# A change to a kernel

A Trainium2 kernel in Tile for eight cores. Each change is traced through the code before it is run; then its result is given, and at the end why.

## The inputs

From the reference program:

~~~python
kernel_name = 'mk_adj_resnorm_d1_adj_r2_b74223'
_drawn_inputs = setup_float32
def setup_float32(seed: int=0):
    np.random.seed(seed)
    _w = jnp.asarray
    def _rec_inputs():
        import jax
        import jax.numpy as jnp
        _gk = jax.random.key(0)
        x = -0.000125 + 0.9999 * jax.random.normal(jax.random.fold_in(_gk, 1), (16, 512, 512), jnp.float32)
        _a = jax.random.bernoulli(jax.random.fold_in(_gk, 2), 0.0078125, (16, 512, 512))
        _a = jnp.logical_or(_a, jnp.swapaxes(_a, -1, -2))
        _a = jnp.logical_or(_a, jnp.eye(512, dtype=bool))
        _af = _a.astype(jnp.float32)
        _af = _af * jax.random.uniform(jax.random.fold_in(_gk, 3), (16, 512, 512), jnp.float32, 0.05, 0.999994)
        adj = _af
        return (x, adj)
    x, adj = _rec_inputs()
    def _L0_gnn_setup():
        import jax, jax.numpy as jnp
        import numpy as np
        B, N, H, E = (64, 256, 512, 4)
        BN_EPS = 1e-05
        key = jax.random.key(0)
        ks = jax.random.split(key, 6)
        x = jax.random.normal(ks[0], (B, N, H), dtype=jnp.float32)
        adj = jax.random.uniform(ks[1], (B, N, N), dtype=jnp.float32)
        stdv = 1.0 / np.sqrt(H)
        expert_w = jax.random.uniform(ks[2], (E, H, H), minval=-stdv, maxval=stdv, dtype=jnp.float32)
        r_std = 1.0 / np.sqrt(H)
        router_w = jax.random.uniform(ks[3], (H, E), minval=-r_std, maxval=r_std, dtype=jnp.float32)
        router_b = jax.random.uniform(ks[4], (E,), minval=-r_std, maxval=r_std, dtype=jnp.float32)
        bn_gamma = jnp.ones((E, H), dtype=jnp.float32)
        bn_beta = jnp.zeros((E, H), dtype=jnp.float32)
        return {'x': x, 'adj': adj, 'router_w': router_w, 'router_b': router_b, 'expert_w': expert_w, 'bn_gamma': bn_gamma, 'bn_beta': bn_beta}
    _L0_gnn_all = _L0_gnn_setup()
    _L0_gnn_in = {k: v for k, v in _L0_gnn_all.items() if k in ('router_w', 'router_b', 'expert_w', 'bn_gamma', 'bn_beta')}
    del _L0_gnn_all
    return {'x': x, 'adj': adj, 'L0_gnn_router_w': _L0_gnn_in['router_w'], 'L0_gnn_router_b': _L0_gnn_in['router_b'], 'L0_gnn_expert_w': _L0_gnn_in['expert_w'], 'L0_gnn_bn_gamma': _L0_gnn_in['bn_gamma'], 'L0_gnn_bn_beta': _L0_gnn_in['bn_beta']}
def setup_float32(seed=0):
    import zlib
    import numpy as np
    out = dict(_drawn_inputs(seed))
    spreads = {'L0_gnn_bn_gamma': (1.0, 0.2), 'L0_gnn_bn_beta': (0.0, 0.1)}
    factors = {}
    for name, (base, spread) in spreads.items():
        noise = np.random.default_rng([zlib.crc32(name.encode()), seed]).standard_normal(out[name].shape)
        drawn = base * np.exp(spread * noise) if base else spread * noise
        out[name] = jnp.asarray(drawn.astype(out[name].dtype))
    for name, factor in factors.items():
        out[name] = (out[name] * factor).astype(out[name].dtype)
    return out
def setup_inputs():
    return {k: jnp.asarray(v).astype(jnp.bfloat16) for k, v in setup_float32(0).items()}
~~~

## The kernel

This version passes the check below.

~~~python
import contextlib
import numpy as np
from concourse import bass, mybir
from concourse.libnrt import PhysicalAddress, get_dma_mask_from_physical, logical_to_physical_core_id
BF = mybir.dt.bfloat16
F32 = mybir.dt.float32
U32 = mybir.dt.uint32
AF = mybir.ActivationFunctionType
ALU = mybir.AluOpType
AX = mybir.AxisListType
ET = mybir.EngineType
EPS = 1e-5
MSGS = [(0, 0, 1), (0, 1, 1), (0, 2, 1), (0, 3, 1), (1, 0, 2), (1, 2, 2)]
NMSG = len(MSGS)
NEAR, FAR = (1, 4, 5), (2, 3, 6, 7)
SEMS = [(0, (r,)) for r in NEAR + FAR] + [(1, NEAR)] + [(1, (r,)) for r in FAR] + [(i, g) for i in range(2, NMSG) for g in (NEAR, FAR)]
NSEM = 3 + len(SEMS)
SPLIT = ((0, 0), (0, 1))
WARM = (512, 512, 512, 256)
LAST = ((0, 192), (192, 384), (384, 512))
ROWS = 7 + len(LAST)
ACT_KC = 3
SUB_KC = (0, 1, 2)
def _sem(i, r):
    return 3 + next(k for k, (m, g) in enumerate(SEMS) if m == i and r in g)
def input_shard_spec():
    s = (("core_a", "core_b", "hbm"), None, None)
    return {"x": s, "adj": s}
def _consts():
    c = np.zeros((128, 160), np.float32)
    c[:, 0:128] = np.eye(128, dtype=np.float32)
    for p in range(128):
        row = min(p % ROWS, 7)
        for j in range(2):
            c[p, 128 + j * 4 + row % 4] = 1.0
        c[p, 144] = row // 4
        c[p, 145:149] = range(4)
    return c
def kernel(tc, ins, outs):
    nc = tc.nc
    out = outs[0]
    x_d, adj_d = ins["x"], ins["adj"]
    rw_d, rb_d = ins["L0_gnn_router_w"], ins["L0_gnn_router_b"]
    w_d, gam_d, bet_d = ins["L0_gnn_expert_w"], ins["L0_gnn_bn_gamma"], ins["L0_gnn_bn_beta"]
    cst_d = nc.inline_tensor(_consts(), name="gnn_consts")
    out_v = out.rearrange("b (p t) k -> p b t k", t=4)
    x_v = x_d.rearrange("b (p t) h -> b p t h", t=4)
    adj_v = adj_d.rearrange("b (p t) m -> b p t m", t=4)
    w_v = w_d.rearrange("e (c p) k -> p e c k", p=128)
    with contextlib.ExitStack() as es:
        sb = es.enter_context(tc.sbuf_pool(name="sb", bufs=1))
        ps_mm = es.enter_context(tc.psum_pool(name="psmm", bufs=6))
        ps_s = es.enter_context(tc.psum_pool(name="pss", bufs=2))
        def T(shape, dt, name):
            return sb.tile(shape, dt, name=name)
        adj = [T([128, 4, 512], BF, f"adj{b}") for b in range(2)]
        x = [T([128, 4, 512], BF, f"x{b}") for b in range(2)]
        adjT = [T([128, 4, 512], BF, f"adjT{b}") for b in range(2)]
        PT = [T([128, 4, 512], BF, f"PT{b}") for b in range(2)]
        W = [T([128, 4, 512], BF, f"W{b}") for b in range(2)]
        oT = [T([128, 4, 512], BF, "oT0")]
        yT = [T([128, 4, 512], BF, f"yT{b}") for b in range(2)]
        yo = [T([128, n, 512], BF, f"yo{i}") for i, (_, _, n) in enumerate(MSGS)]
        rx = [[T([128, n, 512], BF, f"rx{r}_{i}") for i, (_, _, n) in enumerate(MSGS)] for r in range(1, 8)]
        cst = T([128, 160], F32, "cst")
        ident = cst[:, 0:128]
        identb = T([128, 128], BF, "identb")
        onesb = T([128, 512], BF, "onesb")
        ones = T([128, 128], F32, "ones")
        eps = T([128, 1], F32, "eps")
        warm = T([128, 1], F32, "warm")
        rw = T([128, 4, 4], BF, "rw")
        rwf = T([128, 4, 4], F32, "rwf")
        prod = [T([128, 5, 4], F32, f"prod{b}") for b in range(2)]
        rb = T([1, 4], BF, "rb")
        gb = T([128, 2, 4, 4], BF, "gb")
        gbs = T([128, 2, 2, 4, 4], F32, "gbs")
        gbT = T([128, 2, 2, 4], F32, "gbT")
        s8 = [T([128, 8], F32, f"s8_{b}") for b in range(2)]
        mx8 = [T([128, 8], F32, f"mx8_{b}") for b in range(2)]
        idx8 = [T([128, 8], U32, f"idx8_{b}") for b in range(2)]
        idf = T([128, 2], F32, "idf")
        idd = T([ROWS, 1], F32, "idd")
        oh = T([128, 2, 4], F32, "oh")
        pts = [T([128, 4], F32, f"pts{b}") for b in range(2)]
        ptb = [T([128, 4, 2], BF, f"ptb{b}") for b in range(2)]
        st1 = T([128, ROWS], F32, "st1")
        st2 = T([128, ROWS], F32, "st2")
        pay0 = T([ROWS, 1], F32, "pay0")
        pay1 = T([ROWS, 128], F32, "pay1")
        pay2 = T([ROWS, 128], F32, "pay2")
        recv0 = T([8 * ROWS, 1], F32, "recv0")
        recv1 = T([8 * ROWS, 128], F32, "recv1")
        recv2 = T([8 * ROWS, 128], F32, "recv2")
        sel = T([8 * ROWS, 2, 4], BF, "sel")
        sels = T([8 * ROWS, 2, 4], F32, "sels")
        cnt = T([128, 2], F32, "cnt")
        rc = T([128, 2], F32, "rc")
        mean = T([128, 2, 4], F32, "mean")
        m2 = T([128, 2, 4], F32, "m2")
        rs = T([128, 2, 4], F32, "rs")
        betb = T([128, 2, 4], BF, "betb")
        nbeta = T([128, 2, 4], F32, "nbeta")
        junk = T([128, 512], BF, "junk")
        oG = [T([128, 4, 512], BF, f"oG{b}") for b in range(2)]
        nmg = T([128, 2, 4], F32, "nmg")
        shared = [recv0[:], recv1[:], recv2[:]] + [t[:] for r in rx for t in r]
        with tc.collective(replica_groups=[list(range(8))], shared_outs=shared, sems=NSEM + 1) as cc:
            with tc.manual_schedule(engines={ET.PE, ET.DVE, ET.Activation}):
                for t in range(4):
                    nc.sync.dma_start(out=adj[0][:, t:t + 1, :], in_=adj_v[0, :, t:t + 1, :])
                for s0, ns in ((0, 1), (1, 1), (2, 2)):
                    nc.sync.dma_start(out=x[0][:, s0:s0 + ns, :], in_=x_v[0, :, s0:s0 + ns, :])
                nc.sync.dma_start(out=rb[:], in_=rb_d[:].unsqueeze(0))
                nc.sync.dma_start(out=rw[:], in_=rw_d.rearrange("(c p) e -> p c e", p=128))
                nc.sync.dma_start(out=adj[1][:], in_=adj_v[1])
                nc.sync.dma_start(out=x[1][:], in_=x_v[1])
                for g, src in enumerate((gam_d, bet_d)):
                    nc.sync.dma_start(out=gb[:, g, :, :], in_=src.rearrange("e (c p) -> p e c", p=128))
                nc.gpsimd.memset(identb[:], 0.0)
                nc.gpsimd.affine_select(out=identb[:], in_=identb[:], compare_op=ALU.not_equal, fill=1.0, base=0, pattern=[[-1, 128]], channel_multiplier=1)
                nc.gpsimd.dma_start(out=cst[:], in_=cst_d[:, :])
                nc.vector.memset(onesb[:], 1.0)
                nc.vector.memset(eps[:], EPS)
                nc.vector.memset(ones[:], 1.0)
                nc.vector.memset(st1[:, 8:ROWS], 0.0)
                for b in range(2):
                    nc.vector.memset(s8[b][:], -3.0e38)
                    nc.vector.memset(prod[b][:, 4, :], 0.0)
                nc.scalar.activation(warm[:], eps[:], AF.Abs_reciprocal_sqrt)
                wps = ps_s.tile([128, 512], F32, name="wps", tag="s")
                for n in WARM:
                    nc.tensor.matmul(wps[:, 0:n], lhsT=onesb[:, 0:128], rhs=onesb[:, 0:n], start=True, stop=True)
                def transposes(b):
                    for t in range(4):
                        pt = ps_mm.tile([128, 4, 128], BF, name="pt", tag="mm")
                        for s in range(4):
                            nc.tensor.transpose(pt[:, s, :], adj[b][:, t, s:512:4], identb[:])
                        if b == 1 and t == 0:
                            route(0)
                        if t % 2 == 1:
                            nc.vector.tensor_copy(adjT[b][:, :, t * 128:(t + 1) * 128], pt[:])
                        else:
                            nc.scalar.copy(adjT[b][:, :, t * 128:(t + 1) * 128], pt[:])
                def colsum(b):
                    cs = ps_s.tile([128, 4], F32, name="cs", tag="s")
                    for hc in range(4):
                        for s in range(4):
                            nc.tensor.matmul(cs[:, hc:hc + 1], lhsT=x[b][:, s, hc * 128:(hc + 1) * 128], rhs=onesb[:, 0:1], start=(s == 0), stop=(s == 3))
                    nc.vector.tensor_tensor(prod[b][:, 0:4, :], rwf[:], cs[:].unsqueeze(2).broadcast_to([128, 4, 4]), op=ALU.mult)
                def route(b):
                    sc = ps_s.tile([128, 20], F32, name="sc", tag="s")
                    nc.tensor.matmul(sc[:], lhsT=ones[:], rhs=prod[b][:].rearrange("p c e -> p (c e)"), start=True, stop=True)
                    nc.vector.tensor_reduce(s8[b][:, 0:4], sc[:].rearrange("p (c e) -> p e c", c=5), axis=AX.X, op=ALU.add)
                    nc.vector.max(mx8[b][:], s8[b][:])
                    nc.vector.max_index(idx8[b][:], mx8[b][:], s8[b][:])
                    e = nc.sync.value_load(idx8[b][0:1, 0:1], min_val=0, max_val=3)
                    nc.sync.dma_start(out=W[b][:], in_=w_v[:, bass.ds(e, 1), :, :].rearrange("p o c k -> p (o c) k"))
                    nc.vector.tensor_copy(idf[:, b:b + 1], idx8[b][:, 0:1])
                def pmm(b, ps, hc, s):
                    nc.tensor.matmul(ps[:], lhsT=x[b][:, s, hc * 128:(hc + 1) * 128], rhs=adjT[b][:, s, :], start=(s == 0), stop=(s == 3))
                def evac_p(b, hc, ps):
                    if hc % 2 == 0:
                        nc.vector.tensor_scalar(PT[b][:, hc, :], ps[:], 1.0, 0.0, op0=ALU.mult, op1=ALU.add, accum_out=pts[b][:, hc:hc + 1])
                    else:
                        nc.scalar.activation(PT[b][:, hc, :], ps[:], AF.Identity, accum_out=pts[b][:, hc:hc + 1])
                def split_sums(b):
                    nc.vector.tensor_copy(ptb[b][:, :, 0], pts[b][:])
                    nc.vector.tensor_tensor(ptb[b][:, :, 1], pts[b][:], ptb[b][:, :, 0], op=ALU.subtract)
                def out_sums(b):
                    sm = ps_s.tile([128, 4, 2], F32, name="sm", tag="s")
                    for kc in range(4):
                        for hc in range(4):
                            nc.tensor.matmul(sm[:, kc, :], lhsT=W[b][:, hc, kc * 128:(kc + 1) * 128], rhs=ptb[b][:, hc, :], start=(hc == 0), stop=(hc == 3))
                    nc.vector.tensor_reduce(st1[:, 4 * b:4 * b + 4], sm[:], axis=AX.X, op=ALU.add)
                def square(ps, row, n0, n1):
                    nc.scalar.activation(junk[:, n0:n1], ps[:], AF.Square, accum_out=st2[:, row:row + 1])
                def omm(b, kc, n0, n1, row=None, sq=True):
                    row = 4 * b + kc if row is None else row
                    ps = ps_mm.tile([128, n1 - n0], F32, name="mm", tag="mm")
                    for hc in range(4):
                        nc.tensor.matmul(ps[:], lhsT=W[b][:, hc, kc * 128:(kc + 1) * 128], rhs=PT[b][:, hc, n0:n1], start=(hc == 0), stop=(hc == 3))
                    if sq:
                        square(ps, row, n0, n1)
                    return ps
                def centred(b, kc, n0, n1, src, eng=None):
                    (eng or nc.vector).tensor_scalar(oG[b][:, kc, n0:n1], src[:], mean[:, b, kc:kc + 1], gbT[:, 0, b, kc:kc + 1], op0=ALU.subtract, op1=ALU.mult)
                transposes(0)
                nc.vector.tensor_scalar(rwf[:], rw[:], 1.0 / 512.0, None, op0=ALU.mult)
                for b in range(2):
                    nc.vector.tensor_copy(prod[b][0:1, 4, :], rb[:])
                p0 = [ps_mm.tile([128, 512], F32, name="mm", tag="mm") for _ in range(4)]
                for n0 in (0, 256):
                    for s in range(2):
                        for hc in range(4):
                            nc.tensor.matmul(p0[hc][:, n0:n0 + 256], lhsT=x[0][:, s, hc * 128:(hc + 1) * 128], rhs=adjT[0][:, s, n0:n0 + 256], start=(s == 0 and n0 == 0), stop=False)
                for hc in range(4):
                    for s in range(2, 4):
                        pmm(0, p0[hc], hc, s)
                    if hc == 1:
                        colsum(0)
                    if hc == 2:
                        transposes(1)
                    evac_p(0, hc, p0[hc])
                colsum(1)
                for hc in range(4):
                    ps = ps_mm.tile([128, 512], F32, name="mm", tag="mm")
                    for s in range(4):
                        pmm(1, ps, hc, s)
                    if hc == 0:
                        route(1)
                    evac_p(1, hc, ps)
                nc.vector.tensor_tensor(oh[:], cst[:, 145:149].unsqueeze(1).broadcast_to([128, 2, 4]), idf[:].unsqueeze(2).broadcast_to([128, 2, 4]), op=ALU.is_equal)
                nc.vector.tensor_tensor(idd[:], idf[0:ROWS, 1:2], idf[0:ROWS, 0:1], op=ALU.subtract)
                nc.vector.scalar_tensor_tensor(pay0[:], idd[:], cst[0:ROWS, 144:145], idf[0:ROWS, 0:1], op0=ALU.mult, op1=ALU.add)
                inc = cc.remote_dma_broadcast_einops(recv0[:], pay0[:], remote_sem=cc.sems[0], local_sem=cc.sems[NSEM], repeat="R p c -> S (R p) c")
                cc.wait_inc(cc.sems[0], inc, acquire=[recv0[:]])
                for g in range(2):
                    nc.vector.tensor_tensor(gbs[:, g], gb[:, g].unsqueeze(1).broadcast_to([128, 2, 4, 4]), oh[:].unsqueeze(3).broadcast_to([128, 2, 4, 4]), op=ALU.mult)
                    nc.vector.tensor_reduce(gbT[:, g, :, :], gbs[:, g].rearrange("p j e c -> p j c e"), axis=AX.X, op=ALU.add)
                split_sums(1)
                def raw(kc):
                    ps = omm(0, kc, 0, 512, sq=False)
                    nc.vector.tensor_scalar(oT[0][:, kc, :], ps[:], 1.0, 0.0, op0=ALU.mult, op1=ALU.add, accum_out=st1[:, kc:kc + 1])
                    square(ps, kc, 0, 512)
                raw(0)
                nc.vector.scalar_tensor_tensor(sel[:], idf[0:8 * ROWS, :].unsqueeze(2).broadcast_to([8 * ROWS, 2, 4]), recv0[:], cst[0:8 * ROWS, 128:136].rearrange("p (j w) -> p j w", j=2), op0=ALU.is_equal, op1=ALU.mult)
                raw(1)
                nc.vector.tensor_copy(betb[:], gbT[:, 1, :, :])
                nc.vector.tensor_scalar(nbeta[:], gbT[:, 1, :, :], -1.0, None, op0=ALU.mult)
                raw(2)
                cps = ps_s.tile([128, 2], F32, name="cps", tag="s")
                nc.tensor.matmul(cps[:], lhsT=onesb[0:8 * ROWS, 0:128], rhs=sel[:, :, 0], start=True, stop=True)
                nc.vector.tensor_scalar(cnt[:], cps[:], 512.0, 1.0, op0=ALU.mult, op1=ALU.max)
                nc.vector.reciprocal(rc[:], cnt[:])
                nc.vector.tensor_tensor(sels[:], sel[:], rc[0:8 * ROWS, :].unsqueeze(2).broadcast_to([8 * ROWS, 2, 4]), op=ALU.mult)
                out_sums(1)
                raw(3)
                late = [(1, 0, 0, 512, omm(1, 0, 0, 512))]
                tp = ps_s.tile([ROWS, 128], F32, name="tp", tag="s")
                nc.tensor.transpose(tp[:], st1[:], ident)
                nc.vector.tensor_copy(pay1[:], tp[:])
                inc = cc.remote_dma_broadcast_einops(recv1[:], pay1[:], remote_sem=cc.sems[1], local_sem=cc.sems[NSEM], repeat="R p c -> S (R p) c")
                cc.wait_inc(cc.sems[1], inc, acquire=[recv1[:]])
                late.append((1, 1, 0, 512, omm(1, 1, 0, 512)))
                o12 = omm(1, 2, 0, 512)
                q1 = ps_s.tile([128, 2, 4], F32, name="q1", tag="s")
                nc.tensor.matmul(q1[:].rearrange("p j w -> p (j w)"), lhsT=recv1[:], rhs=sels[:].rearrange("p j w -> p (j w)"), start=True, stop=True)
                nc.vector.tensor_copy(mean[:], q1[:])
                nc.vector.scalar_tensor_tensor(m2[:], mean[:], -1.0, mean[:], op0=ALU.mult, op1=ALU.mult)
                nc.vector.scalar_tensor_tensor(nmg[:], mean[:], -1.0, gbT[:, 0, :, :], op0=ALU.mult, op1=ALU.mult)
                centred(0, 2, 0, 256, oT[0][:, 2, 0:256], nc.gpsimd)
                for a in late:
                    centred(*a)
                o13 = [omm(1, 3, n0, n1, 7 + i) for i, (n0, n1) in enumerate(LAST)]
                tiles = [(b, t) for b in range(2) for t in range(4)]
                z = {}
                def halves(ap):
                    return [ap.rearrange("p (c k) -> p c k", c=4)[:, 0:4:3, :], ap[:, 128:384].rearrange("p (c k) -> p c k", c=2)]
                def z_start(bt):
                    xt = x[bt[0]][:, bt[1], :]
                    if bt in SPLIT:
                        z[bt] = [ps_mm.tile([128, 2, 128], F32, name="mm", tag="mm") for _ in range(2)]
                        for zt, xh in zip(z[bt], halves(xt)):
                            nc.tensor.matmul(zt[:], lhsT=identb[:], rhs=xh, start=True, stop=False)
                    else:
                        z[bt] = [ps_mm.tile([128, 512], F32, name="mm", tag="mm")]
                        nc.tensor.matmul(z[bt][0][:], lhsT=identb[:], rhs=xt, start=True, stop=False)
                    for kc in SUB_KC:
                        nc.tensor.matmul(zs(bt, kc), lhsT=betb[:, bt[0], kc:kc + 1].broadcast_to([128, 128]), rhs=identb[:], start=False, stop=False)
                def zs(bt, kc):
                    if len(z[bt]) == 2:
                        return z[bt][kc in (1, 2)][:, kc // 2, :]
                    return z[bt][0][:, kc * 128:(kc + 1) * 128]
                tp2 = ps_s.tile([ROWS, 128], F32, name="tp2", tag="s")
                nc.tensor.transpose(tp2[:], st2[:], ident)
                z_start(tiles[0])
                nc.scalar.copy(pay2[:], tp2[:])
                inc = cc.remote_dma_broadcast_einops(recv2[:], pay2[:], remote_sem=cc.sems[2], local_sem=cc.sems[NSEM], repeat="R p c -> S (R p) c")
                cc.wait_inc(cc.sems[2], inc, acquire=[recv2[:]])
                cc.wait_inc(cc.sems[NSEM], 3 * nc.gpsimd.remote_dma_broadcast_local_sem_inc, acquire_for_writing=[pay0[:], pay1[:], pay2[:]], block_collective=True)
                for kc in (0, 3, 1):
                    centred(0, kc, 0, 512, oT[0][:, kc, :])
                centred(0, 2, 256, 512, oT[0][:, 2, 256:512])
                def centred_act(b, kc, n0, n1, src):
                    nc.scalar.activation(oG[b][:, kc, n0:n1], src[:], AF.Identity, bias=nmg[:, b, kc:kc + 1], scale=gbT[:, 0, b, kc:kc + 1])
                for (n0, n1), ps in zip(LAST, o13):
                    centred_act(1, 3, n0, n1, ps)
                q2 = ps_s.tile([128, 2, 4], F32, name="q2", tag="s")
                nc.tensor.matmul(q2[:].rearrange("p j w -> p (j w)"), lhsT=ident, rhs=m2[:].rearrange("p j w -> p (j w)"), start=True, stop=False)
                nc.tensor.matmul(q2[:].rearrange("p j w -> p (j w)"), lhsT=recv2[:], rhs=sels[:].rearrange("p j w -> p (j w)"), start=False, stop=True)
                nc.scalar.activation(rs[:], q2[:], AF.Abs_reciprocal_sqrt, bias=eps[:])
                z_start(tiles[1])
                z_start(tiles[2])
                def relu(b, n0, n1, kcs, eng=None):
                    for kc in kcs:
                        if kc == ACT_KC:
                            nc.scalar.activation(yT[b][:, kc, n0:n1], oG[b][:, kc, n0:n1], AF.Relu, bias=gbT[:, 1, b, kc:kc + 1], scale=rs[:, b, kc:kc + 1])
                        else:
                            (eng or nc.vector).tensor_scalar(yT[b][:, kc, n0:n1], oG[b][:, kc, n0:n1], rs[:, b, kc:kc + 1], nbeta[:, b, kc:kc + 1], op0=ALU.mult, op1=ALU.max)
                sm_ = {bt: [T([128, k], F32, f"{n}{bt[0]}{bt[1]}") for n, k in (("bs", 12), ("mv", 2), ("r", 1), ("nm", 1))] for bt in tiles}
                def tile_mm(bt):
                    b, t = bt
                    n = len(z[bt])
                    last = (3, 2) if n == 2 else (2,)
                    for kc in (0, 3, 1, 2):
                        nc.tensor.matmul(zs(bt, kc), lhsT=yT[b][:, kc, t * 128:(t + 1) * 128], rhs=identb[:], start=False, stop=(kc in last))
                def more(k):
                    z_start(tiles[k])
                def stats_part(bt, h):
                    bs = sm_[bt][0]
                    zt = z[bt][h]
                    nc.vector.bn_stats(bs[:, 6 * h:6 * h + 6], zt[:].rearrange("p c k -> p (c k)") if bt in SPLIT else zt[:])
                def stats_end(bt):
                    bs, mv, r_, nm = sm_[bt]
                    nc.vector.bn_aggr(mv[:], bs[:, 0:6 * len(z[bt])])
                    nc.scalar.activation(r_[:], mv[:, 1:2], AF.Abs_reciprocal_sqrt, bias=eps[:])
                def tile_out(bt):
                    bs, mv, r_, nm = sm_[bt]
                    i, u = next((i, bt[1] - t0) for i, (b, t0, n) in enumerate(MSGS) if b == bt[0] and t0 <= bt[1] < t0 + n)
                    nc.vector.scalar_tensor_tensor(nm[:], mv[:, 0:1], -1.0, r_[:], op0=ALU.mult, op1=ALU.mult)
                    if len(z[bt]) == 2:
                        ya, yb = halves(yo[i][:, u, :])
                        za, zb = z[bt]
                        nc.scalar.activation(ya, za[:], AF.Identity, bias=nm[:], scale=r_[:])
                        nc.vector.tensor_scalar(yb, zb[:], mv[:, 0:1], r_[:], op0=ALU.subtract, op1=ALU.mult)
                    else:
                        nc.scalar.activation(yo[i][:, u, :], z[bt][0][:], AF.Identity, bias=nm[:], scale=r_[:])
                relu(0, 0, 128, (3, 0, 1, 2))
                relu(0, 128, 256, (2,), nc.gpsimd)
                relu(0, 256, 512, (2,), nc.gpsimd)
                tile_mm((0, 0))
                relu(0, 128, 256, (3,))
                centred_act(1, 2, 0, 512, o12)
                stats_part((0, 0), 0)
                stats_part((0, 0), 1)
                stats_end((0, 0))
                relu(0, 128, 256, (0, 1))
                tile_mm((0, 1))
                tile_out((0, 0))
                relu(0, 256, 512, (3,))
                stats_part((0, 1), 0)
                stats_part((0, 1), 1)
                stats_end((0, 1))
                relu(0, 256, 512, (0, 1))
                tile_out((0, 1))
                z_start(tiles[3])
                tile_mm((0, 2))
                tile_mm((0, 3))
                z_start(tiles[4])
                z_start(tiles[5])
                stats_part((0, 2), 0)
                stats_end((0, 2))
                relu(1, 0, 512, (0,))
                tile_out((0, 2))
                z_start(tiles[6])
                stats_part((0, 3), 0)
                stats_end((0, 3))
                relu(1, 0, 512, (3, 1))
                tile_out((0, 3))
                z_start(tiles[7])
                relu(1, 0, 512, (2,))
                for t in range(4):
                    tile_mm((1, t))
                stats_part((1, 0), 0)
                stats_end((1, 0))
                for t in range(1, 4):
                    stats_part((1, t), 0)
                    stats_end((1, t))
                    tile_out((1, t - 1))
                tile_out((1, 3))
            def store(r, i, src, eng=nc.sync):
                b, t0, nt = MSGS[i]
                eng.dma_start(out=out_v[:, 2 * r + b, t0:t0 + nt, :], in_=src[:])
            for arm in tc.SwitchCoreId([ET.Pool, ET.SP]):
                rank = arm.logical % 8
                base = arm.logical - rank
                if rank == 0:
                    count = {r: get_dma_mask_from_physical(logical_to_physical_core_id(base + r, arm.node_id_4), arm.pa.phys).bit_count()
                             for r in range(1, 8)}
                    store(0, 0, yo[0])
                    for k, (i, group) in enumerate(SEMS):
                        eng = nc.gpsimd if group[0] in NEAR and (i, group[0]) != (0, 1) else nc.sync
                        if i > 0 and group == NEAR:
                            store(0, i, yo[i], nc.gpsimd)
                        cc.wait_inc(cc.sems[3 + k], sum(count[r] for r in group), acquire=[rx[r - 1][i][:] for r in group])
                        for r in group:
                            store(r, i, rx[r - 1][i], eng)
                else:
                    d = PhysicalAddress.from_phys(logical_to_physical_core_id(base, arm.node_id_4), node_id=arm.node_id_4)
                    mask = get_dma_mask_from_physical(arm.pa.phys, d.phys)
                    for i in range(NMSG):
                        cc.remote_dma(rx[rank - 1][i][:], yo[i][:], remote_sem=cc.sems[_sem(i, rank)],
                                      pid=d.pnc, routing_id=d.rid, dma_engine_mask=mask)
~~~

## The check

Each version is built for the chip and then run in the instruction-level simulator with its race detector on. The run must end, and the outputs must be finite and agree with the reference within bounds. A version can fail by a data race, a semaphore race, a deadlock, NaN or inf, wrong values, a read of memory that it has not written, or a refusal by the build. The simulator fills memory that was never written with NaN and refuses most reads of bytes that still belong to an earlier tile. Tile gives a tile its slot at its first write; tiles of one tag take their slots in the order in which the code first writes them, while other ready work may be reordered; a deadlock over slots is found when the kernel is built.

## Change 1, to the kernel above

~~~diff
--- before.py
+++ after.py
@@ -14,7 +14,7 @@
 NMSG = len(MSGS)
 NEAR, FAR = (1, 4, 5), (2, 3, 6, 7)
 SEMS = [(0, (r,)) for r in NEAR + FAR] + [(1, NEAR)] + [(1, (r,)) for r in FAR] + [(i, g) for i in range(2, NMSG) for g in (NEAR, FAR)]
-NSEM = 3 + len(SEMS)
+NSEM = 10
 SPLIT = ((0, 0), (0, 1))
 WARM = (512, 512, 512, 256)
 LAST = ((0, 192), (192, 384), (384, 512))
@@ -22,7 +22,7 @@
 ACT_KC = 3
 SUB_KC = (0, 1, 2)
 def _sem(i, r):
-    return 3 + next(k for k, (m, g) in enumerate(SEMS) if m == i and r in g)
+    return 2 + r
 def input_shard_spec():
     s = (("core_a", "core_b", "hbm"), None, None)
     return {"x": s, "adj": s}
@@ -383,7 +383,8 @@
                         eng = nc.gpsimd if group[0] in NEAR and (i, group[0]) != (0, 1) else nc.sync
                         if i > 0 and group == NEAR:
                             store(0, i, yo[i], nc.gpsimd)
-                        cc.wait_inc(cc.sems[3 + k], sum(count[r] for r in group), acquire=[rx[r - 1][i][:] for r in group])
+                        for r in group:
+                            cc.wait_inc(cc.sems[_sem(i, r)], count[r], acquire=[rx[r - 1][i][:]])
                         for r in group:
                             store(r, i, rx[r - 1][i], eng)
                 else:
@@ -391,4 +392,5 @@
                     mask = get_dma_mask_from_physical(arm.pa.phys, d.phys)
                     for i in range(NMSG):
                         cc.remote_dma(rx[rank - 1][i][:], yo[i][:], remote_sem=cc.sems[_sem(i, rank)],
-                                      pid=d.pnc, routing_id=d.rid, dma_engine_mask=mask)
+                                      local_sem=cc.sems[NSEM], pid=d.pnc, routing_id=d.rid, dma_engine_mask=mask)
+                        cc.wait_inc(cc.sems[NSEM], mask.bit_count(), acquire_for_writing=[yo[i][:]], block_collective=True)
~~~

### Trace

1. Hunks in order.
 - `NSEM = 10`: semaphores 0–2 carry the payload broadcasts, 3–9 the senders, and 10 local completion. The pool becomes `sems=NSEM + 1`, 11 instead of 24.
 - `_sem` returns `2 + r`: one remote semaphore per sender for all six messages.
 - Rank 0's wait: one group wait becomes one wait per sender, of `count[r]`, acquiring `rx[r - 1][i]`.
 - Sender: `local_sem=cc.sems[NSEM]` is added, followed by a `wait_inc` of `mask.bit_count()` on it with `acquire_for_writing=[yo[i][:]]` and `block_collective=True`.
 - No tile, PSUM bank, pool tag or shape changes.

2. Index range. `SEMS` still has 7 + 1 + 4 + 8 = 20 entries, which agrees with the old `NSEM` of 23. It is now only a loop order. `_sem(i, 1)` = 3 and `_sem(i, 7)` = 9; the last index used is 10 of 11. Broadcast semaphores 0, 1 and 2 do not meet 3–9. The old `3 + k` has no remaining user.

3. Does each message get exactly one wait? Take r = 1: (0,(1,)), then (1, NEAR), then (2..5, NEAR), six waits with i rising. Take r = 6: (0,(6,)), (1,(6,)), then (2..5, FAR), six with i rising. Senders issue `for i in range(NMSG)`, the same order. With count c, the thresholds run c, 2c, …, 6c, and total increments are 6c. Both sides derive c from `get_dma_mask_from_physical` with source = sender and destination = rank 0. The counts agree.

4. Can message 1's increments meet the wait for message 0? Without a fence they could: engine A may finish both messages while engine B has finished neither, and the count fills early. The Trainium skill's DMA page warns of this: two transfers in flight on one semaphore can pass a wait before the first has landed, so each in-flight slot needs its own semaphore. The question is whether two are ever in flight from one sender.

5. Sender trips. Trip 0: `cc.remote_dma(rx[rank - 1][0][:], yo[0][:], ...)` adds c to the remote semaphore and signals semaphore 10. Then `cc.wait_inc(cc.sems[NSEM], mask.bit_count(), ..., block_collective=True)` stands before trip 1's `remote_dma`. The flag is what holds back later collective work, rather than only later writers of `yo[0]`. Trip 3 repeats this for `yo[3]`; trip 5 ends with a wait after the last message. One message per sender is therefore in flight at the local-completion level.

6. Does local completion imply that message i's remote increments have landed? The argument name `acquire_for_writing` asks only that the source be free. The same page states that a semaphore increment is a strongly ordered write, landing after every earlier write of that SDMA engine across queues. If each engine writes the remote increment before the local one, c local increments imply c remote ones. If the local one comes first, a remote increment could still be pending on one engine. The printed lines do not show that order, and the Trainium skill does not say. This remains the one open risk, a semaphore race if it goes wrong.

7. Is semaphore 10 clean at trip 0? The three broadcasts all use `local_sem=cc.sems[NSEM]`, and `3 * nc.gpsimd.remote_dma_broadcast_local_sem_inc` is waited with `block_collective=True` before the switch. All their increments are consumed by that wait, so the next c belong to message 0. Whether `remote_dma` adds exactly `mask.bit_count()` locally is not printed; it matches the rule of one increment per participating engine that the remote count already uses.

8. Two consuming engines. For r = 1, message 0 is stored by `nc.sync`, while message 1 goes to `nc.gpsimd`. With rising thresholds on a semaphore that only grows, a wait for c on one queue and 2c on another do not disturb each other. How `wait_inc` lowers is not shown.

9. Deadlock? A sender waits only on its own DMA, never on rank 0. `yo[i]` is written by `tile_out` in message order. Rank 0's waits follow each sender's issue order, and senders have separate semaphores, so no cycle forms.

10. Data access. Each store of `rx[r - 1][i]` is covered by its acquire in the inner loop directly above it. `yo[i]` is written before its send, and nothing rewrites it afterwards, so the new `acquire_for_writing` opens no race.

11. Weighing. No certain fault appears. The riskiest access is rank 0's read of `rx[r - 1][0]` on a semaphore that message 1 also raises; the blocking local wait between the sends closes it, provided local completion follows the remote increments. The forecast is a pass, with a semaphore race as the main alternative.

Verdict before the run: it passes the check (chance of passing: 60 in 100).

### Result

The version failed with a semaphore race.

~~~text
concourse.bass_interp.WorkerRaceCondition: Worker process crashed during simulation: 1 (exit code 1)
Worker 1 raised bass_rust.SemaphoreRace: SP (I-20900) waits for semaphore $104 collective_3_88 >= 16, which can be met by core 1 (I-864) (incremented it to 16) and also by core 1 (I-874) (incremented it to 96): on hardware the wait may pass after either.
~~~

## Trying a fix

Step 6 names this fault. SP's wait for 16 is the message 0 store of `rx[0][0]`, I-864 core 1's first send, and I-874, reaching 6 × 16 = 96, its sixth. Every sender shares the slip, so each semaphore needs one wait that counts all six messages.

~~~diff
--- before.py
+++ after.py
@@ -380,10 +380,10 @@
                              for r in range(1, 8)}
                     store(0, 0, yo[0])
+                    for r in NEAR + FAR:
+                        cc.wait_inc(cc.sems[_sem(0, r)], NMSG * count[r], acquire=[t[:] for t in rx[r - 1]])
                     for k, (i, group) in enumerate(SEMS):
                         eng = nc.gpsimd if group[0] in NEAR and (i, group[0]) != (0, 1) else nc.sync
                         if i > 0 and group == NEAR:
                             store(0, i, yo[i], nc.gpsimd)
-                        for r in group:
-                            cc.wait_inc(cc.sems[_sem(i, r)], count[r], acquire=[rx[r - 1][i][:]])
                         for r in group:
                             store(r, i, rx[r - 1][i], eng)
~~~

Each sender's semaphore receives `NMSG * count[r]` increments, and the one declared wait counts them all, so no increment remains that could meet it early. All six `rx[r - 1]` tiles are acquired before any store. Senders never wait on rank 0 after the broadcasts, so no cycle forms. The main risk left is a hidden fault on `cc.sems[NSEM]`, if `remote_dma` adds another local count than `mask.bit_count()`; core 1 having reached its sixth send speaks against too small a count. Chance of passing: 85 in 100.

The patched version passed the check.

The pass confirms that waiting once for all six messages removes the reported race; the patched version was not run on a chip. It cures the fault with more order than each store needs: rank 0's store of message 0 now waits for message 5 too, so the overlap with later messages of the same sender and the change's per-message waits are given up. The acquires stand before every store of an `rx` tile, not before any store: `store(0, 0, yo[0])` comes first and needs none of them. One semaphore per sender and the local waits stay.

## Why change 1 failed

For a wait for at least a count, an increment that it did not count is safe if ordered after the wait, or after the increments that the wait counted. The settled facts give that rule, and the detector reported an increment that has neither order.

Before the change, each wait counted every increment of its message and group, so nothing could come later on its slot. `return 2 + r` ended that.

The first order is missing because no sender learns of rank 0's wait, which the store of `rx[0][0]` carries. The second is missing because the sender's `block_collective=True` wait counts `cc.sems[NSEM]`, its local completion; the printed lines do not order message 0's remote increments before that.

The counter only grows, and the sends are serialised. On a chip the wait would not pass early, provided local completion follows the remote increments (not run).

The trace in hindsight. Step 4 narrowed the question to "whether two are ever in flight from one sender", and step 5 answered it from the sender's own completion, which orders the next send only after local increments. Step 8 then closed on "rising thresholds on a semaphore that only grows", a reason about values; the check also asks which increment can meet the wait.

Step 6 had the missing order between remote and local increments, one half of the matter. Step 9 held the other half, "A sender waits only on its own DMA, never on rank 0", and used it only against deadlock. Put together, with the 6c increments of step 3, they leave nothing that is shown to order later messages after the first wait or after what it counted.

Step 11 then let the blocking local wait close the risk on an order that step 6 had left unproven, and forecast a pass; it did name a semaphore race as the main alternative. The counts in steps 2 and 3 recount correctly.

To carry over. When several remote sends are merged onto one semaphore, check that something makes each later send follow the receiver's wait for the earlier one, or follow the earlier one's remote increments; the sender's local completion shows neither. Otherwise let one wait count them all, or leave each message a semaphore of its own.
